# A change to a kernel

A Trainium2 kernel in raw Bass. Each change is traced through the code before it is run; then its result is given, and at the end why.

## The inputs

From the reference program:

~~~python
kernel_name = 'mk_vit_tower_d1_tok_img512_r4_8e197e'
~~~

The reference program's inputs, by name, type and shape:

~~~text
x: float32 [128, 3, 196, 196]
L0_tok_W: float32 [128, 588]
L0_tok_b: float32 [128]
L0_tok_token: float32 [1, 128]
L0_tok_pos: float32 [197, 128]
L0_attn_q_proj: float32 [8, 128, 16]
L0_attn_k_proj: float32 [8, 128, 16]
L0_attn_v_proj: float32 [8, 128, 16]
L0_attn_q_bias: float32 [8, 16]
L0_attn_k_bias: float32 [8, 16]
L0_attn_v_bias: float32 [8, 16]
L0_attn_out_w: float32 [128, 128]
L0_ffn_W1: float32 [128, 128]
L0_ffn_b1: float32 [128]
L0_ffn_W2: float32 [128, 128]
L0_ffn_b2: float32 [128]
~~~

## The kernel

This version passes the check below. Parts that the changes do not touch are left out, as marked.

~~~python
import concourse.bass as bass
from concourse import mybir
from contextlib import ExitStack
F32 = mybir.dt.float32
F32R = mybir.dt.float32r
ALU = mybir.AluOpType
ACT = mybir.ActivationFunctionType
AX = mybir.AxisListType
B, C, IMG, GRID, D, H, DK = 128, 3, 196, 14, 128, 8, 16
PATCH = IMG // GRID
NPATCH = GRID * GRID
SEQ = NPATCH + 1
W = SEQ + 1
PAIRS = B // 2
SHIFTS = 3
ROWS = C * PATCH
STEPS = -(-PATCH // SHIFTS)
XW = 2 * GRID * IMG
TILE = ((0, 100), (100, 98))
LAP = ((0, 100), (98, 100))
KEYS = (100, 97)
G = 2
Q4 = 4
EPS = 1e-5
UNITS_T = tuple(tuple(divmod(u, 8) for u in us) for us in (
    (6,), (7,), (8,), (9,), (10,), (11,), (12,), (13,), (), (14, 15), (16,), (17,), (18,), (19,), (20,), (21,)))
def vit_kernel(nc, x, wtok, wq, wk, wv, wo, w1, w2, tril_mask, center, mean, ident, pos2, cls_tok, cls_pos,
               cols, vbias, b2, out):
    ctx = ExitStack()
    with ctx:
        def sb(name, shape, dt=F32):
            return ctx.enter_context(nc.sbuf_tensor(name, shape, dt))
        def sem(name):
            return ctx.enter_context(nc.semaphore(name))
# ... lines 35 to 38 left out
        wq_hl, wk_hl = [[sb(f"{w}_{part}", [D, G, 128], F32R) for part in ("hi", "lo")] for w in ("wq", "wk")]
# ... lines 40 to 42 left out
        w1_sb = sb("w1_sb", [D, D])
        w2_sb = sb("w2_sb", [D, D])
        tril_sb = sb("tril_sb", [D, D])
        center_sb = sb("center_sb", [D, D])
        center_r = sb("center_r", [D, D], F32R)
        mean_sb = sb("mean_sb", [D, D])
        ident_sb = sb("ident_sb", [D, D])
        neg_ident = sb("neg_ident", [D, 100], F32R)
        neg_half = sb("neg_half", [100, 4])
# ... lines 52 to 56 left out
        b2_sb = sb("b2_sb", [100, 4 * D])
        tok_b, b1_c = cols_sb[:, 0:1], cols_sb[:, 1:2]
        eps_c = cols_sb[:, 9:10]
# ... lines 60 to 63 left out
        pixels = [sb(f"pixels{p}", [SHIFTS * ROWS, XW]) for p in range(2)]
        h = [sb(f"h{p}", [D, 2, W]) for p in range(2)]
        h_kept = sb("h_kept", [D, 2, W])
        tok_hl = [[sb(f"tok_{part}{i}", [D, 2, W], F32R) for part in ("hi", "lo")] for i in range(2)]
        xc = [sb(f"xc{i}", [D, 2 * W]) for i in range(2)]
        sq = [sb(f"sq{i}", [D, 2 * W]) for i in range(2)]
        var = [sb(f"var{i}", [100, 4]) for i in range(2)]
        rstd = [sb(f"rstd{i}", [100, 4]) for i in range(2)]
        xhat = [sb(f"xhat{i}", [D, 2 * W]) for i in range(2)]
        xhat_hl = [sb(f"xhat_{part}", [D, 2 * W], F32R) for part in ("hi", "lo")]
        q_sub = sb("q_sub", [128, G, 2, W], F32R)
        q_hl = [sb(f"q_hl{p}", [128, 2, G, W], F32R) for p in range(2)]
# ... lines 76 to 83 left out
        inv = sb("inv", [100, 2, G, Q4])
        o_tok = sb("o_tok", [100, 2, D])
        attn = sb("attn", [D, 2, W])
        pool_tick = sb("pool_tick", [128, 3])
        h2 = sb("h2", [D, 2, W])
        gelu = sb("gelu", [D, 2, W])
        out_sb = [sb(f"out_sb{p}", [100, 2, 2, D]) for p in range(2)]
        bank = [ctx.enter_context(nc.psum_tensor(f"bank{n}", [128, 512], F32)) for n in range(8)]
        M = bank[0:4]
        SA, ST = bank[4:6], bank[6:8]
        Q_BANK, K_BANK = (M[1], M[3]), (M[0], M[1])
        const_in, wtok_in = sem("const_in"), sem("wtok_in")
        pixels_in = [sem(f"pixels_in{p}") for p in range(2)]
        shifts_in = [sem(f"shifts_in{p}") for p in range(2)]
        stored = [sem(f"stored{p}") for p in range(2)]
        setup, weight_split = sem("setup"), sem("weight_split")
        tok_done, xc_done = sem("tok_done"), [sem(f"xc_done{i}") for i in range(2)]
        var_done, spread_done = [[sem(f"{s}{i}") for i in range(2)] for s in ("var_done", "spread_done")]
        q_done, k_done, v_done = sem("q_done"), sem("k_done"), sem("v_done")
        score_done = sem("score_done")
        score_t_done = sem("score_t_done")
        max_t_done, pv_done = sem("max_t_done"), sem("pv_done")
        turn_done, unturn_done = sem("turn_done"), sem("unturn_done")
        oproj_done, ffn1_done, ffn2_done = sem("oproj_done"), sem("ffn1_done"), sem("ffn2_done")
        h_ready, h_kept_ready = sem("h_ready"), sem("h_kept_ready")
        sq_ready, var_ready, rstd_ready, xhat_ready = [
            [sem(f"{s}{i}") for i in range(2)] for s in ("sq_ready", "var_ready", "rstd_ready", "xhat_ready")]
        tok_hl_ready = [sem(f"tok_hl_ready{i}") for i in range(2)]
        xc_kept = sem("xc_kept")
        xhat_hl_ready = sem("xhat_hl_ready")
        q_hl_ready, k_raw_ready, v_ready = sem("q_hl_ready"), sem("k_raw_ready"), sem("v_ready")
        max_ready = sem("max_ready")
# ... lines 116 to 118 left out
        h2_ready, out_ready, gelu_ready = sem("h2_ready"), sem("out_ready"), sem("gelu_ready")
# ... lines 120 to 122 left out
        def upto(eng, s, count):
            if not isinstance(count, int) or count > 0:
                eng.wait_ge(s, count)
        def transposed_units(n, s):
            return [(n, 0, u) if m == 2 else (n - 1, m, u) for m, u in UNITS_T[s]]
        def exists(n):
            return not isinstance(n, int) or 0 <= n < PAIRS
# ... lines 130 to 136 left out
            for n in range(2 * loops + 2, PAIRS + 2):
                body(n, n // 2, n % 2)
        consts = [(wq_sb, wq), (wk_sb, wk), (wv_sb, wv), (wo_sb, wo), (w1_raw, w1), (w2_raw, w2),
                  (tril_sb, tril_mask), (center_sb, center), (mean_sb, mean), (ident_sb, ident),
                  (pos_raw, pos2), (cols_sb, cols), (vb_sb, vbias), (b2_sb, b2)]
        CONSTS = 16 * (len(consts) + 2)
        SETUP = 18
        block = ctx.enter_context(nc.Block())
        @block.sync
        def _(sp):
            def load_pixels(n, half, par):
                if not isinstance(n, int) or n >= 2:
                    sp.wait_ge(tok_done, n - 1)
                for m in range(2):
                    for c in range(C):
                        sp.dma_start(
                            pixels[par][PATCH * c:PATCH * (c + 1), m * XW // 2:(m + 1) * XW // 2],
                            x[bass.ds(2 * n + m, 1), c, :, :].rearrange("m (i p) w -> p (m i) w", p=PATCH),
                        ).then_inc(pixels_in[par], 16)
                sp.wait_ge(pixels_in[par], 96 * (half + 1))
                for s in range(1, SHIFTS):
                    sp.dma_start(pixels[par][ROWS * s:ROWS * (s + 1), 0:XW - s],
                                 pixels[par][0:ROWS, s:XW]).then_inc(shifts_in[par], 16)
            def store(n, half, par):
                sp.wait_ge(out_ready, n + 1)
                tokens = out[bass.ds(2 * n, 2), :, :].rearrange("m t d -> t m d")
                for t0, rows, src in ((0, 100, out_sb[par][0:100, :, 0, :]),
                                      (100, 96, out_sb[par][0:96, :, 1, :]),
                                      (196, 1, out_sb[par][96:97, :, 1, :])):
                    sp.dma_start(tokens[t0:t0 + rows, :, :], src).then_inc(stored[par], 16)
            load_pixels(0, 0, 0)
            load_pixels(1, 0, 1)
# ... lines 169 to 180 left out
        def _(pool):
# ... lines 182 to 184 left out
            def inverse_deviation(i, n):
                pool.wait_ge(var_ready[i], n + 1)
                nc.gpsimd.tensor_tensor(rstd[i][:, :], var[i][:, :], neg_half[:, :], ALU.pow).then_inc(rstd_ready[i], 1)
            def keep_h(n, par):
                pool.wait_ge(h_ready, n + 1)
                upto(pool, h2_ready, n)
                carry_waits(1, h_kept_ready, n)
                nc.gpsimd.tensor_copy(h_kept[:, :, :], h[par][:, :, :]).then_inc(h_kept_ready, 1)
            def low_part_of_k(n, par):
                for g in range(G):
                    pool.wait_ge(k_raw_ready, 2 * n + g + 1)
                    carry_waits(2, k_lo_ready, 2 * n + g)
                    nc.gpsimd.tensor_scalar(k_lo[par][:, :, g, :], k_raw[:, g, :, :], mask_lo, one_16,
                                            ALU.mult, ALU.add).then_inc(k_lo_ready, 1)
            def pair(n, half, par):
                if exists(n - 1):
                    keep_h(n - 1, 1 - par)
                if exists(n - 2):
                    inverse_deviation(1, n - 2)
                if exists(n + 1):
                    inverse_deviation(0, n + 1)
                    low_part_of_k(n + 1, 1 - par)
            pool.wait_ge(setup, SETUP)
            inverse_deviation(0, 0)
            low_part_of_k(0, 0)
            over_pairs(pool, pair)
        @block.scalar
        def _(act):
            def copy_and_square(n):
                act.wait_ge(xc_done[1], n + 1)
                upto(act, xhat_ready[1], n)
                nc.scalar.activation(xc[1][:, :], M[1][:, 0:2 * W], ACT.Copy)
                nc.scalar.activation(sq[1][:, :], M[1][:, 0:2 * W], ACT.Square).then_inc(sq_ready[1], 1)
            def variance(n):
                act.wait_ge(var_done[1], n + 1)
                nc.scalar.activation(var[1][:, :], M[1][0:100, 0:4], ACT.Identity, bias=eps_c[0:100, :])\
                    .then_inc(var_ready[1], 1)
            def q_high(n, g):
                act.wait_ge(q_done, 2 * n + g + 1)
                upto(act, q_hl_ready, 2 * n + g - 1)
                nc.scalar.activation(q_sub[:, g, :, :], Q_BANK[g][:, 0:2 * W], ACT.Identity,
                                     bias=qb_hi[:, g:g + 1], scale=mask_hi).then_inc(q_sub_ready, 1)
            def k_high(n, par, g):
                act.wait_ge(k_done, 2 * n + g + 1)
                nc.scalar.activation(k_hi[par][:, :, g, :], K_BANK[g][:, 0:2 * W], ACT.Identity,
                                     bias=kb[g]).then_inc(k_hi_ready, 1)
            def exp(n, m, u):
                kt, j = divmod(u, Q4)
                act.wait_ge(score_t_done, 16 * n + 8 * m + u + 1)
                nc.scalar.activation(probs[m][0:KEYS[kt], kt, j, :], ST[u % 2][0:KEYS[kt], 0:G * W], ACT.Exp,
                                     scale=DK ** -0.5).then_inc(exp_ready, 1)
# ... lines 236 to 239 left out
            def keep_attn(n, m):
                act.wait_ge(unturn_done, 2 * n + m + 1)
                upto(act, oproj_done, n)
                nc.scalar.activation(attn[:, m, :], M[2][:, 0:W], ACT.Copy).then_inc(attn_ready, 1)
# ... lines 244 to 246 left out
            def pair(n, half, par):
                for s in range(16):
                    if s == 7 and exists(n - 2):
                        ffn_gelu(n - 2)
                    if s == 7 and exists(n - 1):
                        copy_o(n - 1, 0)
                    for p, m, u in transposed_units(n, s):
                        if exists(p):
                            exp(p, m, u)
                    if exists(n - 2):
                        if s == 2:
                            copy_and_square(n - 2)
                        if s == 3:
                            variance(n - 2)
                    if s == 9 and exists(n - 1):
                        keep_attn(n - 1, 0)
                    if exists(n + 1):
                        if s in (11, 12):
                            q_high(n + 1, s - 11)
                        if s in (13, 14):
                            k_high(n + 1, 1 - par, s - 13)
                    if s == 11 and exists(n - 1):
                        copy_o(n - 1, 1)
                    if s == 15 and exists(n - 1):
                        keep_attn(n - 1, 1)
# ... lines 272 to 283 left out
        def _(dve):
            def embed(n, par):
                dve.wait_ge(tok_done, n + 1)
                upto(dve, h_kept_ready, n - 1)
                nc.vector.tensor_tensor(h[par][:, :, 1:SEQ], M[0][:, 0:2 * NPATCH].rearrange("p (m t) -> p m t", m=2),
                                        pos_b[:, :, :], ALU.add).then_inc(h_ready, 1)
            def split_tokens(i, ready, tokens, n):
                dve.wait_ge(ready, n + 1)
                upto(dve, xc_done[i], n)
                nc.vector.tensor_copy(tok_hl[i][0][:, :, :], tokens[:, :, :]).then_inc(tok_hl_ready[i], 1)
                dve.wait_ge(tok_hl_ready[i], 2 * n + 1)
                nc.vector.tensor_tensor(tok_hl[i][1][:, :, :], tokens[:, :, :], tok_hl[i][0][:, :, :].bitcast(F32),
                                        ALU.subtract).then_inc(tok_hl_ready[i], 1)
            def copy_and_square(n):
                dve.wait_ge(xc_done[0], n + 1)
                upto(dve, xhat_ready[0], n)
                nc.vector.tensor_copy(xc[0][:, :], M[0][:, 0:2 * W]).then_inc(xc_kept, 1)
                dve.wait_ge(xc_kept, n + 1)
                nc.vector.tensor_tensor(sq[0][:, :], xc[0][:, :], xc[0][:, :], ALU.mult).then_inc(sq_ready[0], 1)
            def variance(n):
                dve.wait_ge(var_done[0], n + 1)
                nc.vector.tensor_scalar(var[0][:, :], M[0][0:100, 0:4], EPS, None, ALU.add).then_inc(var_ready[0], 1)
            def normalise(i, n):
                dve.wait_ge(spread_done[i], n + 1)
                nc.vector.tensor_tensor(xhat[i][:, :], xc[i][:, :], M[i][:, 0:2 * W], ALU.mult).then_inc(xhat_ready[i], 1)
            def split_xhat(n):
                dve.wait_ge(xhat_ready[0], n + 1)
                upto(dve, v_done, n)
                nc.vector.tensor_copy(xhat_hl[0][:, :], xhat[0][:, :]).then_inc(xhat_hl_ready, 1)
                dve.wait_ge(xhat_hl_ready, 2 * n + 1)
                nc.vector.tensor_tensor(xhat_hl[1][:, :], xhat[0][:, :], xhat_hl[0][:, :].bitcast(F32), ALU.subtract)\
                    .then_inc(xhat_hl_ready, 1)
            def q_split(n, par, g):
                dve.wait_ge(q_sub_ready, 2 * n + g + 1)
                upto(dve, q_max_ready, 2 * n - 2)
                nc.vector.scalar_tensor_tensor(
                    out=q_hl[par][:, :, g, :], in0=Q_BANK[g][:, 0:2 * W].rearrange("p (m t) -> p m t", m=2),
                    scalar=qb[g], in1=q_sub[:, g, :, :].bitcast(F32), op0=ALU.add, op1=ALU.subtract)\
                    .then_inc(q_hl_ready, 1)
# ... lines 323 to 346 left out
            def add_max(n, par, m):
                dve.wait_ge(max_t_done, 2 * n + m + 1)
                nc.vector.scalar_tensor_tensor(
                    out=q_max[m][:, :], in0=q_hl[par][:, m, :, :].rearrange("p g t -> p (g t)").bitcast(F32),
                    scalar=mask_lo, in1=M[3][:, 0:G * W], op0=ALU.mult, op1=ALU.add)\
                    .then_inc(q_max_ready, 1)
            def divide(n, m):
                dve.wait_ge(turn_done, 2 * n + m + 1)
                turned = M[2][0:100, :].rearrange("p (t g j r) -> p t g j r", t=2, g=G, j=Q4)
                upto(dve, o_tok_ready, 2 * n + m)
                nc.vector.reciprocal(inv[:, :, :, :], turned[:, :, :, :, DK]).then_inc(inv_ready, 1)
                dve.wait_ge(inv_ready, 2 * n + m + 1)
                nc.vector.tensor_tensor(
                    o_tok[:, :, :].rearrange("p t (h d) -> p (t h) d", d=DK),
                    M[2][0:100, :].rearrange("p (a r) -> p a r", r=32)[:, :, 0:DK],
                    inv[:, :, :, :].rearrange("p t g j -> p (t g j)").unsqueeze(2).to_broadcast([100, 16, DK]),
                    ALU.mult).then_inc(o_tok_ready, 1)
            def residual(n):
                dve.wait_ge(oproj_done, n + 1)
                dve.wait_ge(h_kept_ready, n + 1)
                nc.vector.tensor_tensor(h2[:, :, :], M[1][:, 0:2 * W].rearrange("p (m t) -> p m t", m=2), h_kept[:, :, :],
                                        ALU.add).then_inc(h2_ready, 1)
            def output(n, half, par):
                dve.wait_ge(ffn2_done, n + 1)
                upto(dve, stored[par], 48 * half)
                for tt, rows in enumerate(KEYS):
                    last = nc.vector.tensor_tensor(
                        out_sb[par][0:rows, :, tt, :],
                        M[1][0:rows, :].rearrange("p (m t d) -> p m t d", m=2, t=2)[:, :, tt, :],
                        b2_sb[0:rows, 0:2 * D].rearrange("p (m d) -> p m d", m=2), ALU.add)
                last.then_inc(out_ready, 1)
            def pair(n, half, par):
                for s in range(16):
                    if s == 1 and exists(n - 1):
                        add_max(n - 1, 1 - par, 1)
                    if s == 1 and exists(n - 2):
                        split_tokens(1, h2_ready, h2, n - 2)
                    if s == 9 and exists(n):
                        add_max(n, par, 0)
                    if exists(n):
                        maximum(n, s // 8, s % 8)
                    if exists(n - 2):
                        if s == 0:
                            residual(n - 2)
                        if s == 5:
                            normalise(1, n - 2)
                        if s == 9:
                            output(n - 2, half - 1, par)
                    if s == 13 and exists(n - 1):
                        divide(n - 1, 1)
                    if exists(n + 1):
                        if s == 4:
                            embed(n + 1, 1 - par)
                        if s == 5:
                            split_tokens(0, h_ready, h[1 - par], n + 1)
                        if s == 6:
                            copy_and_square(n + 1)
                        if s == 8:
                            variance(n + 1)
                        if s == 10:
                            normalise(0, n + 1)
                            split_xhat(n + 1)
                        if s in (11, 12):
                            q_split(n + 1, 1 - par, s - 11)
                        if s in (13, 14):
                            k_split(n + 1, 1 - par, s - 13)
                        if s == 15:
                            v_out(n + 1, 1 - par)
                    if s == 8 and exists(n - 1):
                        divide(n - 1, 0)
            nc.vector.memset(pool_tick[:, :], 0.0).then_inc(setup, 1)
            nc.vector.memset(neg_half[:, :], -0.5).then_inc(setup, 1)
            for p in range(2):
                nc.vector.memset(h[p][:, :, W - 1:W], 0.0).then_inc(setup, 1)
                nc.vector.memset(v[p][:, :, :, :, DK:32], 1.0).then_inc(setup, 1)
            for m in range(2):
                nc.vector.memset(row_max[m][:, :, :, :].bitcast(F32), 0.0).then_inc(setup, 1)
            dve.wait_ge(const_in, CONSTS)
            nc.vector.tensor_scalar(pos_b[:, :, :], pos_raw[:, :, :], tok_b, None, ALU.add).then_inc(setup, 1)
            nc.vector.tensor_copy(center_r[:, :], center_sb[:, :]).then_inc(setup, 1)
            for p in range(2):
                for m in range(2):
                    last = nc.vector.tensor_tensor(h[p][:, m, 0:1], cls_raw[:, 0:1], cls_raw[:, 1:2], ALU.add)
                last.then_inc(setup, 1)
            for i, (w, parts) in enumerate(((wq_sb, wq_hl), (wk_sb, wk_hl))):
                nc.vector.tensor_copy(parts[0][:], w[:]).then_inc(weight_split, 1)
                dve.wait_ge(weight_split, i + 1)
                nc.vector.tensor_tensor(parts[1][:], w[:], parts[0][:].bitcast(F32), ALU.subtract).then_inc(setup, 1)
            nc.vector.tensor_tensor(w1_sb[:, :], w1_raw[:, :], tril_sb[:, :], ALU.mult).then_inc(setup, 1)
            nc.vector.tensor_tensor(w2_sb[:, :], w2_raw[:, :], tril_sb[:, :], ALU.mult).then_inc(setup, 1)
            nc.vector.tensor_scalar(neg_ident[:, :], ident_sb[:, 0:100], -1.0, None, ALU.mult).then_inc(setup, 1)
            nc.vector.tensor_scalar(qb_hi[:, :], cols_sb[:, 5:7], mask_hi, None, ALU.mult).then_inc(setup, 1)
            dve.wait_ge(setup, SETUP)
            embed(0, 0)
            split_tokens(0, h_ready, h[0], 0)
            copy_and_square(0)
            variance(0)
            normalise(0, 0)
            split_xhat(0)
            for g in range(G):
                q_split(0, 0, g)
            for g in range(G):
# ... lines 449 to 452 left out
        def _(pe):
            mm = nc.tensor.matmul
            def embed(n, half, par, t):
                rows = min(SHIFTS, PATCH - SHIFTS * t) * ROWS
                if t == 0:
                    pe.wait_ge(shifts_in[par], 32 * (half + 1))
                    upto(pe, k_raw_ready, 2 * n - 1)
                view = pixels[par][:, :].rearrange("p (r j q) -> p r j q", j=GRID, q=PATCH)
                last = mm(M[0][:, 0:2 * NPATCH], wtok_sb[0:rows, t, :], view[0:rows, :, :, SHIFTS * t],
                          start=t == 0, stop=t == STEPS - 1)
                if t == STEPS - 1:
                    last.then_inc(tok_done, 1)
            def centre(i, n):
                pe.wait_ge(tok_hl_ready[i], 2 * n + 2)
                mm(M[i][:, 0:2 * W], center_r[:, :], tok_hl[i][0][:, :, :], start=True, stop=False)
                mm(M[i][:, 0:2 * W], center_r[:, :], tok_hl[i][1][:, :, :], start=False, stop=True)\
                    .then_inc(xc_done[i], 1)
            def variance(i, n):
                pe.wait_ge(sq_ready[i], n + 1)
                for m in range(2):
                    for tt, (t0, rows) in enumerate(LAP):
                        c = 2 * m + tt
                        last = mm(M[i][0:rows, c:c + 1], sq[i][:, m * W + t0:m * W + t0 + rows], mean_sb[:, 0:1],
                                  start=True, stop=True)
                last.then_inc(var_done[i], 1)
            def spread_deviation(i, n):
                pe.wait_ge(rstd_ready[i], n + 1)
                for m in range(2):
                    for tt, (t0, rows) in enumerate(LAP):
                        c = 2 * m + tt
                        last = mm(M[i][:, m * W + t0:m * W + t0 + rows], rstd[i][0:rows, c:c + 1].to_broadcast([rows, D]),
                                  ident_sb[0:rows, 0:rows], is_transpose=True, start=True, stop=True)
                last.then_inc(spread_done[i], 1)
            THREE = ((0, 0), (1, 0), (0, 1))
            def project_q(n, g):
                pe.wait_ge(xhat_hl_ready, 2 * n + 2)
                if g == 0:
                    upto(pe, out_ready, n - 2)
                else:
                    upto(pe, q_max_ready, 2 * n - 1)
                for i, (a, b) in enumerate(THREE):
                    last = mm(Q_BANK[g][:, 0:2 * W], wq_hl[b][:, g, :], xhat_hl[a][:, :], start=i == 0, stop=i == 2)
                last.then_inc(q_done, 1)
            def project_k(n, g):
                if g == 1:
                    pe.wait_ge(q_hl_ready, 2 * n + 1)
                for i, (a, b) in enumerate(THREE):
                    last = mm(K_BANK[g][:, 0:2 * W], wk_hl[b][:, g, :], xhat_hl[a][:, :], start=i == 0, stop=i == 2)
                last.then_inc(k_done, 1)
            def project_v(n):
                pe.wait_ge(q_hl_ready, 2 * n + 2)
                for m in range(2):
                    for kt, (t0, rows) in enumerate(TILE):
                        c = (2 * m + kt) * D
                        last = mm(M[3][0:rows, c:c + D], xhat[0][:, m * W + t0:m * W + t0 + rows], wv_sb[:, :],
                                  start=True, stop=True)
                last.then_inc(v_done, 1)
# ... lines 510 to 522 left out
            def transpose_max(n, m):
                pe.wait_ge(max_ready, 16 * n + 8 * m + 8)
                if m == 0:
                    pe.wait_ge(v_ready, n + 1)
                elif exists(n + 1):
                    pe.wait_ge(v_ready, n + 2)
                for qt, (t0, rows) in enumerate(TILE):
                    for g in range(G):
                        last = mm(M[3][:, g * W + t0:g * W + t0 + rows], row_max[m][0:rows, qt, g, :],
                                  neg_ident[0:rows, 0:rows], start=True, stop=True)
                last.then_inc(max_t_done, 1)
# ... lines 534 to 575 left out
            def project_out(n):
# ... lines 577 to 579 left out
                else:
                    pe.wait_ge(out_ready, n)
                last = mm(M[1][:, 0:2 * W], wo_sb[:, :], attn[:, :, :], start=True, stop=True)
                last.then_inc(oproj_done, 1)
            def ffn1(n):
                pe.wait_ge(xhat_ready[1], n + 1)
                mm(M[1][:, 0:2 * W], w1_sb[:, :], xhat[1][:, :], start=True, stop=True).then_inc(ffn1_done, 1)
            def ffn2(n, m):
                if m == 0:
                    pe.wait_ge(gelu_ready, n + 1)
                for tt, (t0, _) in enumerate(TILE):
                    rows = KEYS[tt]
                    dst = M[1][0:rows, (2 * m + tt) * D:(2 * m + tt + 1) * D]
                    mm(dst, h2[:, m, t0:t0 + rows], ident_sb[:, :], is_transpose=True, start=True, stop=False)
                    last = mm(dst, gelu[:, m, t0:t0 + rows], w2_sb[:, :], start=False, stop=True)
                if m == 1:
                    last.then_inc(ffn2_done, 1)
            def pair(n, half, par):
                half_next = half if par == 0 else half + 1
                for s in range(16):
                    if exists(n):
                        scores(n, par, s // 8, s % 8)
                    if exists(n - 2):
                        if s == 6:
                            ffn1(n - 2)
                    if s == 1 and exists(n - 1):
                        transpose_max(n - 1, 1)
                    if s == 9 and exists(n):
                        transpose_max(n, 0)
                    if s == 10 and exists(n + 1):
                        spread_deviation(0, n + 1)
                    for p, m, u in transposed_units(n, s):
                        if exists(p):
                            scores_t(p, par if p is n else 1 - par, m, u)
                    if s == 5 and exists(n - 2):
                        spread_deviation(1, n - 2)
                    if s == 13 and exists(n - 1):
                        turn_output(n - 1, 1)
                    if exists(n - 1):
                        if s in (5, 7):
                            weigh_v(n - 1, 1 - par, 0, s // 7)
                        if s in (10, 11):
                            weigh_v(n - 1, 1 - par, 1, s - 10)
                    if exists(n + 1):
                        if s < STEPS:
                            embed(n + 1, half_next, 1 - par, s)
                        if s == 6:
                            centre(0, n + 1)
                        if s in (11, 12):
                            project_q(n + 1, s - 11)
                        if s in (13, 14):
                            project_k(n + 1, s - 13)
                        if s == 15:
                            project_v(n + 1)
                    if s == 8 and exists(n + 1):
                        variance(0, n + 1)
                    if exists(n - 2):
                        if s == 0:
                            project_out(n - 2)
                        if s == 2:
                            centre(1, n - 2)
                        if s == 3:
                            variance(1, n - 2)
                        if s in (8, 9):
                            ffn2(n - 2, s - 8)
                    if exists(n - 1):
                        if s == 8:
                            turn_output(n - 1, 0)
                        if s in (9, 15):
                            turn_back(n - 1, s // 15)
            pe.wait_ge(wtok_in, 16)
            for t in range(STEPS):
                embed(0, 0, 0, t)
            pe.wait_ge(setup, SETUP)
            centre(0, 0)
            variance(0, 0)
            spread_deviation(0, 0)
            for g in range(G):
                project_q(0, g)
            for g in range(G):
# ... lines 660 to 662 left out
def _layout(a):
# ... lines 664 to 667 left out
    wtok = np.zeros((SHIFTS, C, PATCH, STEPS, D), f)
# ... lines 669 to 672 left out
    def twice(w):
        w = np.asarray(w).reshape(G, Q4, D, DK).transpose(2, 0, 1, 3)
        return c(np.stack([w, w], axis=3).reshape(D, G, 128))
    def twice_bias(b):
        b = np.asarray(b).reshape(G, Q4, DK)
        return np.stack([b, b], axis=2).reshape(G, 128).transpose(1, 0)
    wo = c(np.asarray(a["L0_attn_out_w"]).reshape(D, DK, H).transpose(2, 1, 0).reshape(D, D))
# ... lines 680 to 691 left out
    cols[:, 9] = EPS
    pos = np.asarray(a["L0_tok_pos"])
    pos_t = pos[1:].transpose(1, 0)
    mean = np.full((D, D), 1.0 / D, f)
    return dict(
        x=np.asarray(a["x"]), wtok=wtok.reshape(SHIFTS * ROWS, STEPS, D),
        wq=twice(a["L0_attn_q_proj"]), wk=twice(a["L0_attn_k_proj"]),
        wv=c(np.asarray(a["L0_attn_v_proj"]).transpose(1, 0, 2).reshape(D, D)),
        wo=wo,
        w1=c(np.asarray(a["L0_ffn_W1"]).transpose(1, 0)), w2=c(np.asarray(a["L0_ffn_W2"]).transpose(1, 0)),
        tril_mask=np.triu(np.ones((D, D), f)), center=np.eye(D, dtype=f) - mean, mean=mean,
        ident=np.eye(D, dtype=f), pos2=c(np.stack([pos_t, pos_t], axis=1)),
        cls_tok=c(np.asarray(a["L0_tok_token"]).reshape(D, 1)), cls_pos=c(pos[0].reshape(D, 1)), cols=cols,
        vbias=c(np.broadcast_to(np.asarray(a["L0_attn_v_bias"]).reshape(1, 1, D), (100, 2, D)).reshape(100, 2 * D)),
        b2=c(np.broadcast_to(np.asarray(a["L0_ffn_b2"]).reshape(1, 1, D), (100, 4, D)).reshape(100, 4 * D)),
    )
def kernel(**inputs):
# ... lines 709 to 714 left out
    for name, a in _layout(inputs).items():
        a = _np.ascontiguousarray(a)
        arrays[f"in_{name}"] = a
        args[name] = nc.dram_tensor(f"in_{name}", a.shape, _mybir.dt.from_np(a.dtype), kind="ExternalInput").ap()
    out = nc.dram_tensor("out_0", (B, SEQ, D), F32, kind="ExternalOutput").ap()
    vit_kernel(nc, out=out, **args)
# ... lines 721 to 723 left out
~~~

## The check

Each version is built for the chip and then run in the instruction-level simulator with its race detector on. The run must end, and the outputs must be finite and agree with the reference within bounds. A version can fail by a data race, a semaphore race, a deadlock, NaN or inf, wrong values, a read of memory that it has not written, or a refusal by the build. The simulator fills memory that was never written with NaN and refuses most reads of bytes that still belong to an earlier tile.

## Change 1, to the kernel above

~~~diff
--- before.py
+++ after.py
@@ -24,7 +24,7 @@
 EPS = 1e-5
 UNITS_T = tuple(tuple(divmod(u, 8) for u in us) for us in (
     (6,), (7,), (8,), (9,), (10,), (11,), (12,), (13,), (), (14, 15), (16,), (17,), (18,), (19,), (20,), (21,)))
-def vit_kernel(nc, x, wtok, wq, wk, wv, wo, w1, w2, tril_mask, center, mean, ident, pos2, cls_tok, cls_pos,
+def vit_kernel(nc, x, wtok, wq, wk, wv, wo, w1, w2, tril_mask, ident, pos2, cls_tok, cls_pos,
                cols, vbias, b2, out):
     ctx = ExitStack()
     with ctx:
@@ -43,9 +43,6 @@
         w1_sb = sb("w1_sb", [D, D])
         w2_sb = sb("w2_sb", [D, D])
         tril_sb = sb("tril_sb", [D, D])
-        center_sb = sb("center_sb", [D, D])
-        center_r = sb("center_r", [D, D], F32R)
-        mean_sb = sb("mean_sb", [D, D])
         ident_sb = sb("ident_sb", [D, D])
         neg_ident = sb("neg_ident", [D, 100], F32R)
         neg_half = sb("neg_half", [100, 4])
@@ -64,11 +61,11 @@
         pixels = [sb(f"pixels{p}", [SHIFTS * ROWS, XW]) for p in range(2)]
         h = [sb(f"h{p}", [D, 2, W]) for p in range(2)]
         h_kept = sb("h_kept", [D, 2, W])
-        tok_hl = [[sb(f"tok_{part}{i}", [D, 2, W], F32R) for part in ("hi", "lo")] for i in range(2)]
-        xc = [sb(f"xc{i}", [D, 2 * W]) for i in range(2)]
-        sq = [sb(f"sq{i}", [D, 2 * W]) for i in range(2)]
+        stats = [sb(f"stats{i}", [100, 4, 6]) for i in range(2)]
+        moments = [sb(f"moments{i}", [100, 4, 2]) for i in range(2)]
         var = [sb(f"var{i}", [100, 4]) for i in range(2)]
         rstd = [sb(f"rstd{i}", [100, 4]) for i in range(2)]
+        x_tok = [sb(f"x_tok{i}", [100, 4, D]) for i in range(2)]
         xhat = [sb(f"xhat{i}", [D, 2 * W]) for i in range(2)]
         xhat_hl = [sb(f"xhat_{part}", [D, 2 * W], F32R) for part in ("hi", "lo")]
         q_sub = sb("q_sub", [128, G, 2, W], F32R)
@@ -84,8 +81,10 @@
         inv = sb("inv", [100, 2, G, Q4])
         o_tok = sb("o_tok", [100, 2, D])
         attn = sb("attn", [D, 2, W])
-        pool_tick = sb("pool_tick", [128, 3])
+        pool_tick, dve_tick = sb("pool_tick", [128, 3]), sb("dve_tick", [128, 3])
         h2 = sb("h2", [D, 2, W])
+        h2_tok = sb("h2_tok", [100, 4 * D])
+        h2_b2 = sb("h2_b2", [100, 4 * D])
         gelu = sb("gelu", [D, 2, W])
         out_sb = [sb(f"out_sb{p}", [100, 2, 2, D]) for p in range(2)]
         bank = [ctx.enter_context(nc.psum_tensor(f"bank{n}", [128, 512], F32)) for n in range(8)]
@@ -97,8 +96,8 @@
         shifts_in = [sem(f"shifts_in{p}") for p in range(2)]
         stored = [sem(f"stored{p}") for p in range(2)]
         setup, weight_split = sem("setup"), sem("weight_split")
-        tok_done, xc_done = sem("tok_done"), [sem(f"xc_done{i}") for i in range(2)]
-        var_done, spread_done = [[sem(f"{s}{i}") for i in range(2)] for s in ("var_done", "spread_done")]
+        tok_done = sem("tok_done")
+        turned_done, xhat_done = [[sem(f"{s}{i}") for i in range(2)] for s in ("turned_done", "xhat_done")]
         q_done, k_done, v_done = sem("q_done"), sem("k_done"), sem("v_done")
         score_done = sem("score_done")
         score_t_done = sem("score_t_done")
@@ -106,10 +105,10 @@
         turn_done, unturn_done = sem("turn_done"), sem("unturn_done")
         oproj_done, ffn1_done, ffn2_done = sem("oproj_done"), sem("ffn1_done"), sem("ffn2_done")
         h_ready, h_kept_ready = sem("h_ready"), sem("h_kept_ready")
-        sq_ready, var_ready, rstd_ready, xhat_ready = [
-            [sem(f"{s}{i}") for i in range(2)] for s in ("sq_ready", "var_ready", "rstd_ready", "xhat_ready")]
-        tok_hl_ready = [sem(f"tok_hl_ready{i}") for i in range(2)]
-        xc_kept = sem("xc_kept")
+        stats_ready, moments_ready, var_ready, rstd_ready, x_tok_ready, xhat_ready = [
+            [sem(f"{s}{i}") for i in range(2)]
+            for s in ("stats_ready", "moments_ready", "var_ready", "rstd_ready", "x_tok_ready", "xhat_ready")]
+        h2_tok_ready, h2_b2_ready = sem("h2_tok_ready"), sem("h2_b2_ready")
         xhat_hl_ready = sem("xhat_hl_ready")
         q_hl_ready, k_raw_ready, v_ready = sem("q_hl_ready"), sem("k_raw_ready"), sem("v_ready")
         max_ready = sem("max_ready")
@@ -137,7 +136,7 @@
             for n in range(2 * loops + 2, PAIRS + 2):
                 body(n, n // 2, n % 2)
         consts = [(wq_sb, wq), (wk_sb, wk), (wv_sb, wv), (wo_sb, wo), (w1_raw, w1), (w2_raw, w2),
-                  (tril_sb, tril_mask), (center_sb, center), (mean_sb, mean), (ident_sb, ident),
+                  (tril_sb, tril_mask), (ident_sb, ident),
                   (pos_raw, pos2), (cols_sb, cols), (vb_sb, vbias), (b2_sb, b2)]
         CONSTS = 16 * (len(consts) + 2)
         SETUP = 18
@@ -161,8 +160,8 @@
                 sp.wait_ge(out_ready, n + 1)
                 tokens = out[bass.ds(2 * n, 2), :, :].rearrange("m t d -> t m d")
                 for t0, rows, src in ((0, 100, out_sb[par][0:100, :, 0, :]),
-                                      (100, 96, out_sb[par][0:96, :, 1, :]),
-                                      (196, 1, out_sb[par][96:97, :, 1, :])):
+                                      (100, 96, out_sb[par][2:98, :, 1, :]),
+                                      (196, 1, out_sb[par][98:99, :, 1, :])):
                     sp.dma_start(tokens[t0:t0 + rows, :, :], src).then_inc(stored[par], 16)
             load_pixels(0, 0, 0)
             load_pixels(1, 0, 1)
@@ -185,6 +184,10 @@
             def inverse_deviation(i, n):
                 pool.wait_ge(var_ready[i], n + 1)
                 nc.gpsimd.tensor_tensor(rstd[i][:, :], var[i][:, :], neg_half[:, :], ALU.pow).then_inc(rstd_ready[i], 1)
+            def add_b2(n):
+                pool.wait_ge(h2_tok_ready, n + 1)
+                upto(pool, out_ready, n)
+                nc.gpsimd.tensor_tensor(h2_b2[:, :], h2_tok[:, :], b2_sb[:, :], ALU.add).then_inc(h2_b2_ready, 1)
             def keep_h(n, par):
                 pool.wait_ge(h_ready, n + 1)
                 upto(pool, h2_ready, n)
@@ -201,6 +204,7 @@
                     keep_h(n - 1, 1 - par)
                 if exists(n - 2):
                     inverse_deviation(1, n - 2)
+                    add_b2(n - 2)
                 if exists(n + 1):
                     inverse_deviation(0, n + 1)
                     low_part_of_k(n + 1, 1 - par)
@@ -210,15 +214,13 @@
             over_pairs(pool, pair)
         @block.scalar
         def _(act):
-            def copy_and_square(n):
-                act.wait_ge(xc_done[1], n + 1)
-                upto(act, xhat_ready[1], n)
-                nc.scalar.activation(xc[1][:, :], M[1][:, 0:2 * W], ACT.Copy)
-                nc.scalar.activation(sq[1][:, :], M[1][:, 0:2 * W], ACT.Square).then_inc(sq_ready[1], 1)
-            def variance(n):
-                act.wait_ge(var_done[1], n + 1)
-                nc.scalar.activation(var[1][:, :], M[1][0:100, 0:4], ACT.Identity, bias=eps_c[0:100, :])\
-                    .then_inc(var_ready[1], 1)
+            def keep_h2_tok(n):
+                act.wait_ge(turned_done[1], n + 1)
+                upto(act, h2_b2_ready, n)
+                nc.scalar.activation(h2_tok[:, :], M[1][0:100, :], ACT.Copy).then_inc(h2_tok_ready, 1)
+            def keep_xhat(n):
+                act.wait_ge(xhat_done[1], n + 1)
+                nc.scalar.activation(xhat[1][:, :], M[1][:, 0:2 * W], ACT.Copy).then_inc(xhat_ready[1], 1)
             def q_high(n, g):
                 act.wait_ge(q_done, 2 * n + g + 1)
                 upto(act, q_hl_ready, 2 * n + g - 1)
@@ -255,9 +257,9 @@
                             exp(p, m, u)
                     if exists(n - 2):
                         if s == 2:
-                            copy_and_square(n - 2)
-                        if s == 3:
-                            variance(n - 2)
+                            keep_h2_tok(n - 2)
+                        if s == 5:
+                            keep_xhat(n - 2)
                     if s == 9 and exists(n - 1):
                         keep_attn(n - 1, 0)
                     if exists(n + 1):
@@ -287,25 +289,28 @@
                 upto(dve, h_kept_ready, n - 1)
                 nc.vector.tensor_tensor(h[par][:, :, 1:SEQ], M[0][:, 0:2 * NPATCH].rearrange("p (m t) -> p m t", m=2),
                                         pos_b[:, :, :], ALU.add).then_inc(h_ready, 1)
-            def split_tokens(i, ready, tokens, n):
-                dve.wait_ge(ready, n + 1)
-                upto(dve, xc_done[i], n)
-                nc.vector.tensor_copy(tok_hl[i][0][:, :, :], tokens[:, :, :]).then_inc(tok_hl_ready[i], 1)
-                dve.wait_ge(tok_hl_ready[i], 2 * n + 1)
-                nc.vector.tensor_tensor(tok_hl[i][1][:, :, :], tokens[:, :, :], tok_hl[i][0][:, :, :].bitcast(F32),
-                                        ALU.subtract).then_inc(tok_hl_ready[i], 1)
-            def copy_and_square(n):
-                dve.wait_ge(xc_done[0], n + 1)
-                upto(dve, xhat_ready[0], n)
-                nc.vector.tensor_copy(xc[0][:, :], M[0][:, 0:2 * W]).then_inc(xc_kept, 1)
-                dve.wait_ge(xc_kept, n + 1)
-                nc.vector.tensor_tensor(sq[0][:, :], xc[0][:, :], xc[0][:, :], ALU.mult).then_inc(sq_ready[0], 1)
-            def variance(n):
-                dve.wait_ge(var_done[0], n + 1)
-                nc.vector.tensor_scalar(var[0][:, :], M[0][0:100, 0:4], EPS, None, ALU.add).then_inc(var_ready[0], 1)
+            def statistics(i, n):
+                dve.wait_ge(turned_done[i], n + 1)
+                for c in range(4):
+                    last = nc.vector.bn_stats(stats[i][:, c, :], M[i][0:100, c * D:(c + 1) * D])
+                last.then_inc(stats_ready[i], 1)
+                dve.wait_ge(stats_ready[i], n + 1)
+                nc.vector.tensor_tensor(dve_tick[:, i + 1:i + 2], dve_tick[:, 0:1], dve_tick[:, 0:1], ALU.add)
+                for c in range(4):
+                    last = nc.vector.bn_aggr(moments[i][:, c, :], stats[i][:, c, :])
+                last.then_inc(moments_ready[i], 1)
+                dve.wait_ge(moments_ready[i], n + 1)
+                nc.vector.tensor_scalar(var[i][:, :], moments[i][:, :, 1], EPS, None, ALU.add).then_inc(var_ready[i], 1)
             def normalise(i, n):
-                dve.wait_ge(spread_done[i], n + 1)
-                nc.vector.tensor_tensor(xhat[i][:, :], xc[i][:, :], M[i][:, 0:2 * W], ALU.mult).then_inc(xhat_ready[i], 1)
+                dve.wait_ge(rstd_ready[i], n + 1)
+                upto(dve, xhat_done[i], n)
+                for c in range(4):
+                    last = nc.vector.tensor_scalar(x_tok[i][:, c, :], M[i][0:100, c * D:(c + 1) * D],
+                                                   moments[i][:, c, 0:1], rstd[i][:, c:c + 1], ALU.subtract, ALU.mult)
+                last.then_inc(x_tok_ready[i], 1)
+            def keep_xhat(n):
+                dve.wait_ge(xhat_done[0], n + 1)
+                nc.vector.tensor_copy(xhat[0][:, :], M[0][:, 0:2 * W]).then_inc(xhat_ready[0], 1)
             def split_xhat(n):
                 dve.wait_ge(xhat_ready[0], n + 1)
                 upto(dve, v_done, n)
@@ -369,18 +374,14 @@
             def output(n, half, par):
                 dve.wait_ge(ffn2_done, n + 1)
                 upto(dve, stored[par], 48 * half)
-                for tt, rows in enumerate(KEYS):
-                    last = nc.vector.tensor_tensor(
-                        out_sb[par][0:rows, :, tt, :],
-                        M[1][0:rows, :].rearrange("p (m t d) -> p m t d", m=2, t=2)[:, :, tt, :],
-                        b2_sb[0:rows, 0:2 * D].rearrange("p (m d) -> p m d", m=2), ALU.add)
+                dve.wait_ge(h2_b2_ready, n + 1)
+                last = nc.vector.tensor_tensor(out_sb[par][:, :, :, :].rearrange("p m t d -> p (m t d)"), M[1][0:100, :],
+                                               h2_b2[:, :], ALU.add)
                 last.then_inc(out_ready, 1)
             def pair(n, half, par):
                 for s in range(16):
                     if s == 1 and exists(n - 1):
                         add_max(n - 1, 1 - par, 1)
-                    if s == 1 and exists(n - 2):
-                        split_tokens(1, h2_ready, h2, n - 2)
                     if s == 9 and exists(n):
                         add_max(n, par, 0)
                     if exists(n):
@@ -388,23 +389,23 @@
                     if exists(n - 2):
                         if s == 0:
                             residual(n - 2)
-                        if s == 5:
+                        if s == 2:
+                            statistics(1, n - 2)
+                        if s == 3:
                             normalise(1, n - 2)
-                        if s == 9:
-                            output(n - 2, half - 1, par)
+                    if s == 8 and exists(n + 1):
+                        normalise(0, n + 1)
+                    if s == 9 and exists(n - 2):
+                        output(n - 2, half - 1, par)
                     if s == 13 and exists(n - 1):
                         divide(n - 1, 1)
                     if exists(n + 1):
                         if s == 4:
                             embed(n + 1, 1 - par)
-                        if s == 5:
-                            split_tokens(0, h_ready, h[1 - par], n + 1)
                         if s == 6:
-                            copy_and_square(n + 1)
-                        if s == 8:
-                            variance(n + 1)
+                            statistics(0, n + 1)
                         if s == 10:
-                            normalise(0, n + 1)
+                            keep_xhat(n + 1)
                             split_xhat(n + 1)
                         if s in (11, 12):
                             q_split(n + 1, 1 - par, s - 11)
@@ -415,6 +416,7 @@
                     if s == 8 and exists(n - 1):
                         divide(n - 1, 0)
             nc.vector.memset(pool_tick[:, :], 0.0).then_inc(setup, 1)
+            nc.vector.memset(dve_tick[:, :], 0.0).then_inc(setup, 1)
             nc.vector.memset(neg_half[:, :], -0.5).then_inc(setup, 1)
             for p in range(2):
                 nc.vector.memset(h[p][:, :, W - 1:W], 0.0).then_inc(setup, 1)
@@ -423,7 +425,6 @@
                 nc.vector.memset(row_max[m][:, :, :, :].bitcast(F32), 0.0).then_inc(setup, 1)
             dve.wait_ge(const_in, CONSTS)
             nc.vector.tensor_scalar(pos_b[:, :, :], pos_raw[:, :, :], tok_b, None, ALU.add).then_inc(setup, 1)
-            nc.vector.tensor_copy(center_r[:, :], center_sb[:, :]).then_inc(setup, 1)
             for p in range(2):
                 for m in range(2):
                     last = nc.vector.tensor_tensor(h[p][:, m, 0:1], cls_raw[:, 0:1], cls_raw[:, 1:2], ALU.add)
@@ -438,10 +439,9 @@
             nc.vector.tensor_scalar(qb_hi[:, :], cols_sb[:, 5:7], mask_hi, None, ALU.mult).then_inc(setup, 1)
             dve.wait_ge(setup, SETUP)
             embed(0, 0)
-            split_tokens(0, h_ready, h[0], 0)
-            copy_and_square(0)
-            variance(0)
+            statistics(0, 0)
             normalise(0, 0)
+            keep_xhat(0)
             split_xhat(0)
             for g in range(G):
                 q_split(0, 0, g)
@@ -462,27 +462,23 @@
                           start=t == 0, stop=t == STEPS - 1)
                 if t == STEPS - 1:
                     last.then_inc(tok_done, 1)
-            def centre(i, n):
-                pe.wait_ge(tok_hl_ready[i], 2 * n + 2)
-                mm(M[i][:, 0:2 * W], center_r[:, :], tok_hl[i][0][:, :, :], start=True, stop=False)
-                mm(M[i][:, 0:2 * W], center_r[:, :], tok_hl[i][1][:, :, :], start=False, stop=True)\
-                    .then_inc(xc_done[i], 1)
-            def variance(i, n):
-                pe.wait_ge(sq_ready[i], n + 1)
+            def turn_tokens(i, ready, tokens, n):
+                pe.wait_ge(ready, n + 1)
                 for m in range(2):
                     for tt, (t0, rows) in enumerate(LAP):
-                        c = 2 * m + tt
-                        last = mm(M[i][0:rows, c:c + 1], sq[i][:, m * W + t0:m * W + t0 + rows], mean_sb[:, 0:1],
-                                  start=True, stop=True)
-                last.then_inc(var_done[i], 1)
-            def spread_deviation(i, n):
-                pe.wait_ge(rstd_ready[i], n + 1)
+                        c = (2 * m + tt) * D
+                        last = mm(M[i][0:rows, c:c + D], tokens[:, m, t0:t0 + rows], ident_sb[:, :],
+                                  is_transpose=True, start=True, stop=True)
+                last.then_inc(turned_done[i], 1)
+            def turn_xhat(i, n):
+                pe.wait_ge(x_tok_ready[i], n + 1)
+                if i == 1:
+                    pe.wait_ge(h2_tok_ready, n + 1)
                 for m in range(2):
                     for tt, (t0, rows) in enumerate(LAP):
-                        c = 2 * m + tt
-                        last = mm(M[i][:, m * W + t0:m * W + t0 + rows], rstd[i][0:rows, c:c + 1].to_broadcast([rows, D]),
+                        last = mm(M[i][:, m * W + t0:m * W + t0 + rows], x_tok[i][0:rows, 2 * m + tt, :],
                                   ident_sb[0:rows, 0:rows], is_transpose=True, start=True, stop=True)
-                last.then_inc(spread_done[i], 1)
+                last.then_inc(xhat_done[i], 1)
             THREE = ((0, 0), (1, 0), (0, 1))
             def project_q(n, g):
                 pe.wait_ge(xhat_hl_ready, 2 * n + 2)
@@ -587,11 +583,9 @@
             def ffn2(n, m):
                 if m == 0:
                     pe.wait_ge(gelu_ready, n + 1)
-                for tt, (t0, _) in enumerate(TILE):
-                    rows = KEYS[tt]
-                    dst = M[1][0:rows, (2 * m + tt) * D:(2 * m + tt + 1) * D]
-                    mm(dst, h2[:, m, t0:t0 + rows], ident_sb[:, :], is_transpose=True, start=True, stop=False)
-                    last = mm(dst, gelu[:, m, t0:t0 + rows], w2_sb[:, :], start=False, stop=True)
+                for tt, (t0, rows) in enumerate(LAP):
+                    last = mm(M[1][0:rows, (2 * m + tt) * D:(2 * m + tt + 1) * D], gelu[:, m, t0:t0 + rows], w2_sb[:, :],
+                              start=True, stop=True)
                 if m == 1:
                     last.then_inc(ffn2_done, 1)
             def pair(n, half, par):
@@ -599,20 +593,15 @@
                 for s in range(16):
                     if exists(n):
                         scores(n, par, s // 8, s % 8)
-                    if exists(n - 2):
-                        if s == 6:
-                            ffn1(n - 2)
                     if s == 1 and exists(n - 1):
                         transpose_max(n - 1, 1)
                     if s == 9 and exists(n):
                         transpose_max(n, 0)
-                    if s == 10 and exists(n + 1):
-                        spread_deviation(0, n + 1)
                     for p, m, u in transposed_units(n, s):
                         if exists(p):
                             scores_t(p, par if p is n else 1 - par, m, u)
-                    if s == 5 and exists(n - 2):
-                        spread_deviation(1, n - 2)
+                    if s == 10 and exists(n + 1):
+                        turn_xhat(0, n + 1)
                     if s == 13 and exists(n - 1):
                         turn_output(n - 1, 1)
                     if exists(n - 1):
@@ -624,22 +613,22 @@
                         if s < STEPS:
                             embed(n + 1, half_next, 1 - par, s)
                         if s == 6:
-                            centre(0, n + 1)
+                            turn_tokens(0, h_ready, h[1 - par], n + 1)
                         if s in (11, 12):
                             project_q(n + 1, s - 11)
                         if s in (13, 14):
                             project_k(n + 1, s - 13)
                         if s == 15:
                             project_v(n + 1)
-                    if s == 8 and exists(n + 1):
-                        variance(0, n + 1)
                     if exists(n - 2):
                         if s == 0:
                             project_out(n - 2)
-                        if s == 2:
-                            centre(1, n - 2)
-                        if s == 3:
-                            variance(1, n - 2)
+                        if s == 1:
+                            turn_tokens(1, h2_ready, h2, n - 2)
+                        if s == 5:
+                            turn_xhat(1, n - 2)
+                        if s == 6:
+                            ffn1(n - 2)
                         if s in (8, 9):
                             ffn2(n - 2, s - 8)
                     if exists(n - 1):
@@ -651,9 +640,8 @@
             for t in range(STEPS):
                 embed(0, 0, 0, t)
             pe.wait_ge(setup, SETUP)
-            centre(0, 0)
-            variance(0, 0)
-            spread_deviation(0, 0)
+            turn_tokens(0, h_ready, h[0], 0)
+            turn_xhat(0, 0)
             for g in range(G):
                 project_q(0, g)
             for g in range(G):
@@ -692,14 +680,13 @@
     cols[:, 9] = EPS
     pos = np.asarray(a["L0_tok_pos"])
     pos_t = pos[1:].transpose(1, 0)
-    mean = np.full((D, D), 1.0 / D, f)
     return dict(
         x=np.asarray(a["x"]), wtok=wtok.reshape(SHIFTS * ROWS, STEPS, D),
         wq=twice(a["L0_attn_q_proj"]), wk=twice(a["L0_attn_k_proj"]),
         wv=c(np.asarray(a["L0_attn_v_proj"]).transpose(1, 0, 2).reshape(D, D)),
         wo=wo,
         w1=c(np.asarray(a["L0_ffn_W1"]).transpose(1, 0)), w2=c(np.asarray(a["L0_ffn_W2"]).transpose(1, 0)),
-        tril_mask=np.triu(np.ones((D, D), f)), center=np.eye(D, dtype=f) - mean, mean=mean,
+        tril_mask=np.triu(np.ones((D, D), f)),
         ident=np.eye(D, dtype=f), pos2=c(np.stack([pos_t, pos_t], axis=1)),
         cls_tok=c(np.asarray(a["L0_tok_token"]).reshape(D, 1)), cls_pos=c(pos[0].reshape(D, 1)), cols=cols,
         vbias=c(np.broadcast_to(np.asarray(a["L0_attn_v_bias"]).reshape(1, 1, D), (100, 2, D)).reshape(100, 2 * D)),
~~~

### Trace

1. The diff, in order.
 - Signature, `consts`, `_layout`: `center` and `mean` go.
 - SBUF: center, mean, `tok_hl`, `xc`, `sq` go. `stats`, `moments`, `x_tok`, `dve_tick`, `h2_tok`, `h2_b2` arrive.
 - Semaphores: `xc_done`, `var_done`, `spread_done`, `sq_ready`, `tok_hl_ready`, `xc_kept` go. `turned_done`, `xhat_done`, `stats_ready`, `moments_ready`, `x_tok_ready`, `h2_tok_ready`, `h2_b2_ready` arrive.
 - Store: rows 2:98 and 98:99 of the second tile.
 - Pool: `add_b2`. ACT: `keep_h2_tok` at s=2, `keep_xhat` at s=5.
 - DVE: `statistics`, new `normalise`, `keep_xhat`, one-instruction `output`, new slots.
 - PE: `turn_tokens`, `turn_xhat`, `ffn2` on LAP without the h2 transpose, new slots.

2. Does SETUP = 18 still hold? Ticks and neg_half are 3, h and v memsets 4, row_max 2, pos_b 1, cls 2, weight parts 2, w1, w2, neg_ident, qb_hi 4. The sum is 18: `dve_tick` replaces `center_r`. CONSTS follows `len(consts)`.

3. Space: removed are 1536 B of constants, 6336 of `tok_hl` and 6336 of `xc` and `sq`. Added are about 8.5 KiB. SBUF shrinks. Semaphores: 11 go and 12 arrive, net one more.

4. Geometry of `turn_tokens`. For m=0, tt=1: stationary `tokens[:, 0, 98:198]` is [128,100], moving ident [128,128], output M[i][0:100, 128:256]. The four c values 0, 128, 256, 384 fill 512 columns, one bank. Column 197 of h is memset to 0; `residual` writes column 197 of h2. Each start clears bits, not data, as the Trainium skill's PSUM page states, so the earlier quarters survive.

5. `statistics`. Each `bn_stats` takes [100,128] from PSUM to `stats[i][:, c, :]` of 6; `bn_aggr` gives mean and variance in 2. The aggregate waits for `stats_ready[i]` n+1, from the last of four in-order instructions, and `moments_ready` guards the `var` read. The dve_tick read finds zeros from the memset, behind SETUP. `moments[i][:, :, 1]` is [100,4], matching `var`. Pool raises it to -0.5. The pad token has variance 0 + EPS, hence a finite value, and xhat 0.

6. `normalise`: waits `rstd_ready[i]`; all 100 rows by 4 by 128 of `x_tok` are written before `turn_xhat`. It has one PSUM tensor and two fp32 SBUF scalars, which is legal. Overwrite of `x_tok` at n waits `xhat_done[i]` n. `moments` of n-1 is last read by `normalise` n-1, which precedes on the DVE queue the `bn_stats` whose `stats_ready[i]` n+1 the DVE waits for before `bn_aggr`. `var` at n overwrites what Pool read: `rstd_ready` of n-1 was waited.

7. `turn_xhat`: [rows,128] stationary and a rows-square identity give [128,rows] at m*198+t0. Columns 98 and 99 are written twice with the same token. It overwrites M[i], whose readers are bn_stats and normalise (closed by `x_tok_ready`) and, for i=1, ACT (closed by `pe.wait_ge(h2_tok_ready, n + 1)`).

8. M[1] over one pair: project_out s0, residual, turn_tokens after `h2_ready`, turn_xhat s5, ACT keep_xhat, ffn1 after `xhat_ready[1]`, ffn2 after `gelu_ready`, output, then project_q after `out_ready`. M[0]: embed, DVE add, turn_tokens after `h_ready`, turn_xhat s10, keep_xhat, split_xhat; project_k comes after q_hl_ready. Single-owner in both chains.

9. Do two engines meet in M[1] after `turned_done[1]`? ACT `keep_h2_tok` waits only `turned_done[1]` and h2_b2; DVE `statistics(1)` waits only `turned_done[1]`. Both read M[1][0:100] and nothing orders them. The Trainium skill's PSUM page says that reads against reads in one bank and quadrant raise the collision on silicon. Neither access writes, so no byte depends on the order; whether the check counts two reads as a conflict is not settled by the code. This remains the open risk.

10. Buffers with new readers. h[p] is read by PE; embed two pairs later follows DVE's `turned_done[0]` wait. h2 is read by PE; the next residual follows the `turned_done[1]` wait. xhat[0] is read by project_v, earlier on PE than the turn_xhat whose `xhat_done` DVE waits on, and matmuls complete in order. xhat[1] is the same with ffn1.

11. `h2_tok` overwrite waits `h2_b2_ready` n; `h2_b2` overwrite waits `out_ready` n. b2_sb is 100 by 512, loaded before SETUP. GpSimd touches only SBUF.

12. Deadlock, middle trip n=10. Pool: keep_h(9) needs h2_ready 9, from residual(8) at DVE s0. inverse_deviation(1,8) needs DVE s2, which needs PE s1, and PE s1 needs DVE s0. add_b2(8) needs ACT s2 and output(7), the previous trip. inverse_deviation(0,11) needs DVE s6, which needs PE s6, which needs h_ready 12 at DVE s4 and tok_done at PE s4. DVE s8 normalise(0,11) needs that Pool result. PE s10 needs DVE s8; DVE s10 needs PE s10. PE s6 ffn1 needs ACT s5, which needs PE s5, which needs DVE s3. No cycle. The prologue runs embed, turn, statistics, Pool, normalise, turn_xhat, keep_xhat. On the last trip, n=65, only the n-2 chain remains, and add_b2(63) finds h2_tok_ready 64.

13. Output. ffn2 for tt=1 gives tokens 98..197; token 100 is row 2 and token 196 is row 98, matching the store. Row sums are h2 + b2 + gelu·w2. `stored` still gains 48 per pair. gelu column 197 is now read; `ffn_gelu` is left out. An unwritten pad would affect output row 99, which is not stored, but the printed lines do not settle it.

14. Left out: project_out, ffn_gelu, k_split, carry_waits. Nothing printed contradicts them.

15. Weighing: bytes, counts and orders all close. The riskiest new access is the pair of unordered reads of M[1] in step 9; against overwrite it is closed by the `h2_tok_ready` wait in `turn_xhat`. The forecast is a pass, with a bank-conflict report as the main alternative and the gelu pad behind it.

Verdict before the run: it passes the check (chance of passing: 68 in 100).

### Result

The version failed with a data race.

~~~text
PsumBankConflict: PSUM bank conflict (core 0): Activation READ(bank1) and the earlier DVE READ(bank1) both use PSUM bank 1, partitions 0-31, and nothing orders them: the earlier instruction is DVE instruction #142 and engine Activation is only synchronized with DVE instructions through #136.
Prior Instruction I-1162 : DVE BNStats out=[dt.float32@stats1_set+18:[[24, 100], [1, 6]]] in=[dt.float32@bank1_set+384:[[512, 100], [1, 128]]]  update:S[stats_ready1]++1
Current Instruction I-518 : ACT Activation wait:S[h2_b2_ready]>=R[Activation_tmp_498] out=[dt.float32@h2_tok_set:[[512, 100], [1, 512]]] in=[dt.float32@bank1_set:[[512, 100], [1, 512]], 0, 1, 0] func=ActivationFunctionType.Copy  update:S[h2_tok_ready]++1
~~~

## Trying a fix

Step 9 found this fault. DVE instruction #142 is the c=3 `bn_stats` of `statistics(1)` (`stats1_set+18`, `bank1_set+384`); ACT I-518 is the copy in `keep_h2_tok`, synchronized only through #136. A repair must order that copy after the statistics and before the M[1] reads of `normalise(1)`.

~~~diff
--- before.py
+++ after.py
@@ -216,5 +216,5 @@
         def _(act):
             def keep_h2_tok(n):
-                act.wait_ge(turned_done[1], n + 1)
+                act.wait_ge(stats_ready[1], n + 1)
                 upto(act, h2_b2_ready, n)
                 nc.scalar.activation(h2_tok[:, :], M[1][0:100, :], ACT.Copy).then_inc(h2_tok_ready, 1)
@@ -304,4 +304,6 @@
             def normalise(i, n):
                 dve.wait_ge(rstd_ready[i], n + 1)
+                if i == 1:
+                    dve.wait_ge(h2_tok_ready, n + 1)
                 upto(dve, xhat_done[i], n)
                 for c in range(4):
~~~

The fourth `bn_stats` increments `stats_ready[1]` behind the other three, so the copy follows all four reads, and `normalise(1)` follows the copy. The new chain runs DVE s2, ACT s2, DVE s3; the copy otherwise needs only `add_b2` of the previous pair, so no cycle shows. `bn_aggr` does not touch M[1]. The remaining risks are the gelu pad column and left-out waits around bank 1, which this early stop could have hidden. Chance of passing: 82 in 100.

The patched version passed the check.

The run confirms that the copy and the DVE reads of M[1] are now ordered, and the check reports no other fault; it was not run on a chip. The order that the try says a repair "must" make is one choice: the copy could instead be ordered before the statistics, which was not run. The copy also needs more than `add_b2` of the previous pair: it stands behind the `exp` of s = 2 on the ACT queue, which waits on `score_t_done`. The body of `scores_t` is left out, so the absence of a cycle there rests on the run. The patch cures the fault. It gives up any overlap of `keep_h2_tok` with the four `bn_stats` of `statistics(1)` and with `normalise(1)`. The wait in `normalise` was not tested alone. PE's `h2_tok_ready` wait in `turn_xhat` is now implied through `x_tok_ready[1]`.

## Why change 1 failed

The Trainium skill's PSUM page gives the deciding rule: two engines may not access one bank and quadrant at the same time, reads against reads included. Before the change ACT alone read the centred values in M[1], and after `residual` DVE next read that bank only when PE had overwritten it and raised `spread_done[1]`. On a chip, overlapping ScalarE and VectorE reads raise `PSUM_COLLISION`, status 1004, and mostly return wrong data.

The trace in hindsight. Step 9 found the pair and the rule, then said "whether the check counts two reads as a conflict is not settled by the code". The result reports it as a data race. Its argument that "no byte depends on the order" is false on a chip, where colliding reads mostly return wrong data. Step 15's "bytes, counts and orders all close" is false for the same reason; the wait it cites guards only the overwrite. Step 8's "Single-owner in both chains" is false, since ACT and DVE share M[1] after `turned_done[1]`. Its "project_k comes after q_hl_ready" is also wrong for M[0]: `project_k` waits on `q_hl_ready` only for `g == 1`, while M[0] is written with g = 0, and there the order comes from the `xhat_hl_ready` wait in `project_q`. Step 5's pad token of variance 0 is shown only for i = 0: for i = 1 `residual` adds a projection of `attn` in column 197, which the printed lines do not show to be zero.

No step paired ACT's copy with `normalise(1, n)`, whose waits in the failing version, `rstd_ready[1]` and `xhat_done[1]`, order nothing with it.

Step 3's "about 8.5 KiB" is 8460 bytes, nearer 8.3 KiB; SBUF still shrinks. The gelu pad doubt of step 13 concerns a read that the patched version keeps, and it passed.

To carry over. When a change lets two engines read one PSUM bank in the same 32-partition quadrant, require an order between each read of the one and each read of the other, later reads such as `normalise` included. That both are reads closes nothing.
